# A change to a kernel

A Trainium2 kernel in raw Bass for eight cores. Each change is traced through the code before it is run; then its result is given, and at the end why.

## The inputs

The reference program's inputs, by name, type and shape, before any split over the cores:

~~~text
L0_attn_x: float32 [16, 1024, 256]
L0_attn_W_ret: float32 [256, 256]
L0_attn_b_ret: float32 [256]
L0_attn_ln1_scale: float32 [256]
L0_attn_ln1_bias: float32 [256]
L0_attn_W1: float32 [256, 1024]
L0_attn_b1: float32 [1024]
L0_attn_W2: float32 [1024, 256]
L0_attn_b2: float32 [256]
L0_attn_ln2_scale: float32 [256]
L0_attn_ln2_bias: float32 [256]
L0_ffn_W_fc: float32 [1024, 256]
L0_ffn_ln_w: float32 [1024]
L0_ffn_ln_b: float32 [1024]
L0_ffn_W_proj: float32 [256, 1024]
~~~

## The kernel

This version passes the check below. Parts that the changes do not touch are left out, as marked.

~~~python
from contextlib import ExitStack
import concourse.bass as bass
from concourse import mybir
F32 = mybir.dt.float32
F16 = mybir.dt.float16
U32 = mybir.dt.uint32
ALU = mybir.AluOpType
ACT = mybir.ActivationFunctionType
AX_X = mybir.AxisListType.X
P = 128
H = 256
F = 1024
KC = H // P
FC = F // P
TILES = 4
TOK = TILES * P
HALF = 512
NG = 4
# ... lines 19 to 25 stand in the diff
EPS = 1e-5
COLUMNS, _next = {}, 0
for _name, _width in (("b_ret", KC), ("s1", KC), ("bias1", KC), ("b1", FC), ("ln_w", FC), ("ln_b", FC)):
    COLUMNS[_name] = (_next, _next + _width)
    _next += _width
N_COLUMNS = _next
ROWS = ("s1", "bias1", "b2", "s2", "bias2")
S_RET, S_W1, S_W1_RAW, S_B1, S_BIAS1, S_W2, S_LNW, S_LNB = range(8)
S_GELU = S_W1_RAW
X0T_AT, GATES_AT, STAT1_AT, RET_AT, X2T_AT = 1, 3, 2, 5, 6
VARIANCE_AT, STATX_AT = 4, 2
XHAT_AT = 2
X0T0_AT, GATES0_AT, STATX0_AT = 3, 4, 7
# ... lines 39 to 45 stand in the diff
CENTRE_AT, OUT_AT = 2, {2: (4, 6), 3: (4, None)}
PARTS_AT = 5
def preln_retention_ffn_ternary_kernel(nc, x, W_ret, W1, W2, W_fcT, W_projT, columns, b_rows, out):
    B, S, _ = x.shape
    BLOCKS = B * S // TOK
    assert S == 2 * TOK and BLOCKS == 4
    LAST = BLOCKS - 1
    X1_BY_VECTOR = (0,)
    TAIL = range(1, BLOCKS)
    x_flat = x.rearrange("b s d -> (b s) d")
    out_flat = out.rearrange("b s d -> (b s) d")
    with ExitStack() as ctx:
        def sb(name, shape, dt=F32):
            return ctx.enter_context(nc.sbuf_tensor(name, shape, dt))
        def sem(name):
            return ctx.enter_context(nc.semaphore(name))
        wret_hi, wret_lo = sb("wret_hi", [P, KC, H], F16), sb("wret_lo", [P, KC, H], F16)
        w1_hi, w1_lo = sb("w1_hi", [P, KC, F], F16), sb("w1_lo", [P, KC, F], F16)
        w2_hi, w2_lo = sb("w2_hi", [P, FC, H], F16), sb("w2_lo", [P, FC, H], F16)
        qfc = sb("qfc", [P, KC, F], F16)
        qproj = sb("qproj", [P, FC, H], F16)
        wret_raw, w1_raw = sb("wret_raw", [P, KC, H]), sb("w1_raw", [P, KC, F])
        wfc_raw, wproj_raw = sb("wfc_raw", [P, KC, F]), sb("wproj_raw", [P, FC, H])
# ... lines 69 to 72 left out
        def column(name):
            return cols[:, slice(*COLUMNS[name])]
# ... lines 75 to 80 left out
        abs_sum = sb("abs_sum", [P, 2])
# ... lines 82 to 84 left out
        sq_sum, sq_all = sb("sq_sum", [P, 8]), sb("sq_all", [P, 8])
# ... lines 86 to 90 left out
        x_in, x_bias = sb("x_in", [P, 2, TILES, H]), sb("x_bias", [P, 2, TILES, H])
        x0, hs, xhat = sb("x0", [P, TILES, H]), sb("hs", [P, TILES, H]), sb("xhat", [P, TILES, H])
# ... lines 93 to 99 left out
        xhT_hi, xhT_lo = sb("xhT_hi", [P, KC, TOK], F16), sb("xhT_lo", [P, KC, TOK], F16)
# ... lines 101 to 113 left out
        parts = wret_raw[:].rearrange("p c n -> p (c n)").bitcast(F16).rearrange("p (c m) -> p c m", m=P)
# ... lines 115 to 124 left out
        acc = [ctx.enter_context(nc.psum_tensor(f"acc{j}", [P, 2, H], F32)) for j in range(2)]
        ring = [ctx.enter_context(nc.psum_tensor(f"ring{j}", [P, HALF], F32)) for j in range(NG)]
        front = [ctx.enter_context(nc.psum_tensor(f"front{j}", [P, HALF], F32)) for j in range(2)]
        b1_sums, w2_sums, abs_sums_all = acc[1][:, 0, 0:FC], acc[1][:, 0, FC:FC + 3], acc[0][:, 0, 0:2]
        loaded = {n: sem(f"loaded_{n}") for n in ("W_ret", "W1", "W2", "W_fc", "W_proj", "cols", "rows")}
        constants = sem("constants")
        sums_ret, sums_w1, sums_w2, sums_abs = (sem(n) for n in ("sums_ret", "sums_w1", "sums_w2", "sums_abs"))
        squares_w1 = sem("squares_w1")
        totals_ret, totals_w1, totals_w2, totals_abs = (
            sem(n) for n in ("totals_ret", "totals_w1", "totals_w2", "totals_abs"))
        dve_setup = sem("dve_setup")
        ret_scaled, w1_scaled, w2_scaled = sem("ret_scaled"), sem("w1_scaled"), sem("w2_scaled")
# ... lines 137 to 152 left out
        x0_ready, xbias_ready = sem("x0_ready"), sem("xbias_ready")
        x0_transposed, x0_hi, x0_lo = sem("x0_transposed"), sem("x0_hi"), sem("x0_lo")
        gates_ready, tanh_ready, scan_ready = sem("gates_ready"), sem("tanh_ready"), sem("scan_ready")
        ret_back, hs_ready = sem("ret_back"), sem("hs_ready")
        xhat_first = sem("xhat_first")
        xhat_ready, hmul_done, hres_ready = sem("xhat_ready"), sem("hmul_done"), sem("hres_ready")
        xh_transposed, xh_hi, xh_lo = sem("xh_transposed"), sem("xh_hi"), sem("xh_lo")
        up1, gelu1, g1_hi, g1_lo = sem("up1"), sem("gelu1"), sem("g1_hi"), sem("g1_lo")
        down1, z_ready = sem("down1"), sem("z_ready")
        zn_done, zmul_done, z_shifted, x1_ready = (sem(n) for n in ("zn_done", "zmul_done", "z_shifted", "x1_ready"))
        x2_ready, x1b_ready, gback_ready = sem("x2_ready"), sem("x1b_ready"), sem("gback_ready")
        x2_transposed, x2_hi, x2_lo = sem("x2_transposed"), sem("x2_hi"), sem("x2_lo")
        up2, gelu2 = sem("up2"), sem("gelu2")
        g2_hi, g2_lo, squared = sem("g2_hi"), sem("g2_lo"), sem("squared")
        g_started, g_added, sq_added = sem("g_started"), sem("g_added"), sem("sq_added")
        g_totals, sq_totals, g_means, g_diff = (
            sem(n) for n in ("g_totals", "sq_totals", "g_means", "g_diff"))
        down2, centred, y_ready = sem("down2"), sem("centred"), sem("y_ready")
        moved = sem("moved")
        x0_first = sem("x0_first")
# ... lines 173 to 180 stand in the diff
            return {1: STAT1_FIRST_AT, LAST: STAT1_LATE_AT}.get(k, STAT1_AT)
        def store_tiles(b):
            return 1 if b == LAST else 2
        def x2t_at(k):
            return X2T_FIRST_AT if k == 1 else X2T_AT
        def statx_at(k):
            return {0: STATX0_AT, 1: STATX1_AT}.get(k, STATX_AT)
        def early(k):
            return EARLY if k in (1, LAST) else 0
        def runs(b):
            return 0 <= b < BLOCKS
        def loads_of(b):
            return 16 * (b // 2) if b % 2 == 0 else 16 * (b // 2 + 1)
        @block.sync
        def _(sp):
            def tokens(flat, b, first=0, tiles=TILES):
                return flat[b * TOK + first * P:b * TOK + (first + tiles) * P, :].rearrange("(t p) d -> p t d", p=P)
            def load(b):
                sp.dma_start(x_in[:, b % 2], tokens(x_flat, b)).then_inc(x_loaded[b % 2], 16)
            def weight(dst, src, name):
# ... lines 201 to 207 stand in the diff
            weight(wfc_raw[:], W_fcT, "W_fc")
            sp.dma_start(rows[:].rearrange("p n d -> p (n d)"), b_rows.partition_broadcast(P))\
                .then_inc(loaded["rows"], 16)
            weight(wproj_raw[:], W_projT, "W_proj")
            for k in range(-1, BLOCKS + 2):
                if runs(k + 3) and runs(k + 1):
                    sp.wait_ge(xbias_ready, nth(k + 1, 1, 1))
                    load(k + 3)
                if runs(k - 2):
                    b = k - 2
                    step = store_tiles(b)
                    for t in range(0, TILES, step):
                        sp.wait_ge(y_ready, nth(b, TILES, t + step))
                        sp.dma_start(tokens(out_flat, b, t, step), y[:, b % 2, t:t + step])\
# ... lines 222 to 225 left out
        def _(pool):
# ... lines 227 to 230 left out
            pool.affine_select(out=ident[:], in_=ident[:], compare_op=ALU.not_equal, fill=1.0,
                               base=0, pattern=[[-1, P]], channel_multiplier=1).then_inc(constants, 1)
            pool.memset(expo[:], -0.5).then_inc(constants, 1)
            pool.memset(halves[:], 0.5).then_inc(constants, 1)
            pool.wait_ge(constants, 6)
            def inverse_root(n, b):
                pool.wait_ge(st_ready[n], nth(b, 1, 1))
                pool.tensor_tensor(rstd[n][:], var_eps[n][:], expo[:], ALU.pow).then_inc(rs_done[n], 1)
                pool.wait_ge(rs_done[n], nth(b, 1, 1))
            def normalise(dst, src, n, done, first=0):
                for t in range(first, TILES):
                    last = pool.tensor_scalar(dst[:, t], src[:, t], neg_mean[n][:, t:t + 1],
                                              rstd[n][:, t:t + 1], ALU.add, ALU.mult)
                last.then_inc(done, 1)
# ... lines 245 to 253 stand in the diff
                    .then_inc(w1_lo_rest, 1)
            def gate_roots(b):
                inverse_root("g", b)
                pool.tensor_scalar(g_back[:], rstd["g"][:], gate_back[:, 0:1], None, ALU.mult)\
                    .then_inc(gback_ready, 1)
            def add_bias(b):
                pool.tensor_tensor(x_bias[:, b % 2], x_in[:, b % 2], over_tiles(bias2_row), ALU.add)\
                    .then_inc(xbias_ready, 1)
            def add_square(b, c):
                pool.wait_ge(squared, nth(b, FC, c + 1))
                if c > 1:
                    pool.wait_ge(sq_added, nth(b, FC - 1, c - 1))
                total = g_sum[b % 2][:, 1]
# ... lines 267 to 272 stand in the diff
                pool.tensor_tensor(h_res[:, b % 2], xhat[:], over_tiles(s1_row), ALU.mult).then_inc(hmul_done, 1)
                pool.wait_ge(hmul_done, nth(b, 1, 1))
                pool.tensor_tensor(h_res[:, b % 2], h_res[:, b % 2], over_tiles(hbias_row), ALU.add)\
                    .then_inc(hres_ready, 1)
            def x2_out(b):
                inverse_root("1", b)
                normalise(x2, x1_of[b], "1", x2_ready)
            def add_row(b):
                pool.wait_ge(x2_ready, nth(b, 1, 1))
                if b == 0:
                    pool.wait_ge(ternary_rows_ready, 2)
                pool.tensor_tensor(x1_of[b], x1_of[b], over_tiles(bp_row), ALU.add).then_inc(x1b_ready, 1)
            def zero_and_picks():
                pool.wait_ge(wret_lo_done, 1)
# ... lines 287 to 292 left out
            def z_normalised(k):
                inverse_root("z", k)
                normalise(x1_of[k], z, "z", zn_done)
# ... lines 296 to 301 left out
            def hidden_normalised(b):
                inverse_root("h", b)
                normalise(xhat, hs, "h", xhat_ready)
            def next_x(b):
                inverse_root("x", b)
                normalise(x0, x_in[:, b % 2], "x", x0_ready)
# ... lines 308 to 311 left out
            def first_layers():
# ... lines 313 to 315 left out
                inverse_root("z", 0)
# ... lines 317 to 336 left out
            def second_layers():
# ... lines 338 to 342 left out
                    if c == 4:
                        z_to_x1(LAST)
                for c in range(1, FC):
                    add_square(2, c)
                    if c == 2:
                        gate_roots(1)
                    if c == 3:
                        x2_out(LAST)
                for c in range(1, FC):
                    add_square(LAST, c)
                    if c == 1:
                        gate_roots(2)
                    if c == 3:
                        add_row(LAST)
# ... lines 357 to 370 stand in the diff
            pool.wait_ge(xhat_first, 1)
            residual(0)
            first_layers()
# ... lines 374 to 379 stand in the diff
            def high_parts(b, dst, transposed, done):
                for m in range(KC):
                    act.wait_ge(transposed, nth(b, KC, m + 1))
                    act.activation(dst[:, m], front[m][:], ACT.Copy).then_inc(done, 1)
            def gates_tanh(b):
                for m in range(KC):
                    act.wait_ge(gates_ready, nth(b, KC, m + 1))
                    act.activation(tanh[:, m], front[m][:], ACT.Tanh, bias=bret_half[:, m:m + 1],
                                   scale=ret_scale[:, 0:1]).then_inc(tanh_ready, 1)
            def abs_sums(n):
                act.wait_ge(loaded[("W_fc", "W_proj")[n]], 16)
                act.activation(scratch[n], (wfc_raw, wproj_raw)[n][:].rearrange("p c d -> p (c d)"), ACT.Abs,
                               accum_out=abs_sum[:, n:n + 1]).then_inc(sums_abs, 1)
            def below(n):
# ... lines 394 to 399 left out
            def w2_high(half):
                cut = slice(half * FC // 2, (half + 1) * FC // 2)
                act.activation(w2_hi[:, cut], w2_raw[:, cut], ACT.Copy, scale=part_inv[:, S_W2:S_W2 + 1])\
                    .then_inc(w2_hi_done, 1)
            def gelu_second(b, c):
                g = ring[c % NG]
                act.wait_ge(up2, nth(b, FC, c + 1))
                act.activation(g[:], g[:], ACT.Gelu, scale=1.0 / NORM_SCALE).then_inc(gelu2, 1)
            def squares(b, c):
# ... lines 409 to 417 left out
                act.activation(dst, ring[c % NG][:], ACT.Square).then_inc(squared, 1)
            def start_sum(b):
                if b >= 2:
                    act.wait_ge(g_totals, nth(b - 2, 1, 1))
                act.activation(g_sum[b % 2][:, 0], ring[0][:], ACT.Copy).then_inc(g_started, 1)
# ... lines 423 to 428 left out
                                   acc[j][:].rearrange("p t d -> p (t d)"), ACT.Copy).then_inc(moved, 1)
            def gelu_and_high(k, c):
                g = ring[c % NG]
                act.wait_ge(up1, nth(k, FC, c + 1))
                act.activation(g[:], g[:], ACT.Gelu_apprx_tanh, bias=b1_full[:, c:c + 1],
                               scale=w1_scale[:, 0:1]).then_inc(gelu1, 1)
                act.wait_ge(gelu1, nth(k, FC, c + 1))
                act.activation(g1T_hi[:, c], g[:], ACT.Copy, scale=part_inv[:, S_GELU:S_GELU + 1])\
                    .then_inc(g1_hi, 1)
            def step(k):
                for c in range(FC):
                    if runs(k):
                        gelu_and_high(k, c)
                    if k == 0 and c == 0:
# ... lines 443 to 449 stand in the diff
                    if c == x2t_at(k) and k in (1, 2):
                        high_parts(k - 1, x2T[(k - 1) % 2][0], x2_transposed, x2_hi)
                for c in range(FC):
                    if k == 1:
                        second(k - 1, c)
                    if c == (XHAT_AT if k == 1 else 0) and runs(k + 1):
                        high_parts(k + 1, xhT_hi, xh_transposed, xh_hi)
            def second(b, c):
                gelu_second(b, c)
                act.wait_ge(gelu2, nth(b, FC, c + 1))
                act.activation(g2T_hi[:, c], ring[c % NG][:], ACT.Copy, scale=gate_col[:, c:c + 1])\
                    .then_inc(g2_hi, 1)
                squares(b, c)
                if c == 0:
                    start_sum(b)
            def second_layers():
                for b in TAIL:
                    for c in range(FC):
                        second(b, c)
                        if c == 0 and b > 1:
                            product_out(b - 1)
                        if c == X2T_SECOND_AT.get(b):
                            high_parts(b + 1, x2T[(b + 1) % 2][0], x2_transposed, x2_hi)
            act.wait_ge(loaded["W_ret"], 16)
            act.activation(square[:, 0], wret_raw[:].rearrange("p c n -> p (c n)"), ACT.Square,
                           accum_out=sq_sum[:, S_RET:S_RET + 1]).then_inc(sums_ret, 1)
            act.wait_ge(ret_scaled, 1)
# ... lines 477 to 488 stand in the diff
            act.wait_ge(w1_scaled, 2)
# ... lines 490 to 498 stand in the diff
            for k in range(BLOCKS):
                step(k)
            second_layers()
        @block.vector
        def _(dve):
            count = [0]
            def go(instruction):
                count[0] += 1
                instruction.then_inc(dve_setup, 1)
            def settle():
                dve.wait_ge(dve_setup, count[0])
            def link(instruction):
                go(instruction)
                settle()
            def small_columns():
                dve.wait_ge(loaded["cols"], 16)
                for n, name in enumerate(("b1", "bias1", "ln_w", "ln_b")):
                    go(dve.tensor_reduce(out=small[:, n:n + 1], in_=column(name), axis=AX_X, op=ALU.max,
                                         apply_absolute_value=True))
                go(dve.tensor_tensor(s1_sq[:], column("s1"), column("s1"), ALU.mult))
                link(dve.tensor_scalar(bret_half[:], column("b_ret"), 0.5, None, ALU.mult))
                go(dve.tensor_tensor(sq_sum[:, S_B1:S_BIAS1 + 1], small[:, 0:2], small[:, 0:2], ALU.mult))
                link(dve.tensor_tensor(sq_sum[:, S_LNW:S_LNB + 1], small[:, 2:4], small[:, 2:4], ALU.mult))
# ... lines 522 to 531 left out
            def retention_scale():
                dve.wait_ge(totals_ret, 1)
                power_roots(slice(S_RET, S_RET + 1), ring[0][:, 0:1])
                powers(slice(S_RET, S_RET + 1), ret_scaled, 1)
                dve.tensor_scalar(ret_scale[:], pow2[:, S_RET:S_RET + 1], 0.5 / (NORM_SCALE * PART_SCALE), None,
                                  ALU.mult).then_inc(ret_scaled, 1)
            def retention_low():
                dve.wait_ge(wret_hi_done, 1)
                dve.scalar_tensor_tensor(wret_lo[:], wret_raw[:], part_inv[:, S_RET:S_RET + 1], wret_hi[:],
                                         ALU.mult, ALU.subtract).then_inc(wret_lo_done, 1)
            def w1_squares():
                dve.wait_ge(sums_w1, KC)
                link(dve.tensor_tensor(w1s_sq[:], w1_sq[:], s1_sq[:], ALU.mult))
                for n, src in ((S_W1, w1s_sq), (S_W1_RAW, w1_sq)):
                    dve.tensor_reduce(out=sq_sum[:, n:n + 1], in_=src[:], axis=AX_X, op=ALU.add)\
                        .then_inc(squares_w1, 1)
            def w1_root():
                dve.wait_ge(totals_w1, 1)
                power_roots(slice(S_W1, S_W1 + 1), ring[2][:, 0:1])
            def w1_scales():
                powers(slice(S_W1, S_W1 + 1), w1_scaled, 1)
                dve.tensor_scalar(w1_inv[:], column("s1"), part_inv[:, S_W1:S_W1 + 1], None, ALU.mult)\
                    .then_inc(w1_scaled, 1)
                link(dve.tensor_scalar(w1_scale[:], pow2[:, S_W1:S_W1 + 1], 1.0 / (NORM_SCALE * PART_SCALE), None,
                                       ALU.mult))
            def w1_low():
                dve.wait_ge(w1_hi_done, 1)
                dve.scalar_tensor_tensor(w1_lo[:, 0], w1_raw[:, 0], w1_inv[:, 0:1], w1_hi[:, 0],
                                         ALU.mult, ALU.subtract).then_inc(w1_lo_done, 1)
            def hidden_sums():
                go(dve.tensor_copy(sq_all[:, S_W1_RAW:S_BIAS1 + 1], ring[2][:, 1:4]))
                go(dve.tensor_copy(w1s_total[:], ring[2][:, 0:1]))
            def hidden_scales():
                dve.wait_ge(totals_w2, 1)
                gelu_sq = sq_all[:, S_GELU:S_GELU + 1]
                settle()
                go(dve.tensor_copy(sq_all[:, S_W2:S_LNB + 1], w2_sums))
                link(dve.tensor_tensor(gelu_sq, gelu_sq, sq_all[:, S_BIAS1:S_BIAS1 + 1], ALU.mult))
                link(dve.tensor_scalar(gelu_sq, gelu_sq, float(KC), sq_all[:, S_B1:S_B1 + 1], ALU.mult, ALU.add))
                link(dve.scalar_tensor_tensor(gelu_sq, w1s_total[:], float(H), gelu_sq, ALU.mult, ALU.add))
                power_roots(slice(S_GELU, S_LNB + 1), sq_all[:, S_GELU:S_LNB + 1])
                powers(slice(S_GELU, S_LNB + 1), w2_scaled, 1)
                dve.wait_ge(b1_products, 1)
                dve.tensor_tensor(b1_full[:], b1_sums, column("b1"), ALU.add).then_inc(b1_ready, 1)
            def thresholds():
                dve.wait_ge(totals_abs, 1)
                dve.tensor_scalar(thr[:], abs_sums_all, 0.5 / (H * F), 0.5e-6, ALU.mult, ALU.add)\
                    .then_inc(abs_read, 1)
                dve.wait_ge(abs_read, 1)
                dve.tensor_scalar(nthr[:], thr[:], -1.0, None, ALU.mult).then_inc(nthr_ready, 1)
# ... lines 582 to 590 left out
            def w2_low(half):
                dve.wait_ge(w2_hi_done, half + 1)
                cut = slice(half * FC // 2, (half + 1) * FC // 2)
                dve.scalar_tensor_tensor(w2_lo[:, cut], w2_raw[:, cut], part_inv[:, S_W2:S_W2 + 1], w2_hi[:, cut],
                                         ALU.mult, ALU.subtract).then_inc(w2_lo_done, 1)
            def bias_rows():
                dve.wait_ge(loaded["rows"], 16)
                dve.tensor_scalar(s1_row, s1_row, 1.0 / NORM_SCALE, None, ALU.mult).then_inc(rows_ready, 1)
                dve.tensor_tensor(hbias_row, hbias_row, b2_row, ALU.add).then_inc(rows_ready, 1)
            def ternary(n, half):
                raw, dst = ((wfc_raw, qfc), (wproj_raw, qproj))[n]
                cut = slice(half * raw.shape[1] // 2, (half + 1) * raw.shape[1] // 2)
                flat, flat_dst = (t[:, cut].rearrange("p c d -> p (c d)") for t in (raw, dst))
                dve.wait_ge(below_done[n], 1)
                dve.scalar_tensor_tensor(flat_dst, flat, thr[:, n:n + 1], scratch[n][:, half * F:(half + 1) * F],
# ... lines 606 to 648 left out
            def moments_x(b):
                dve.wait_ge(x_loaded[b % 2], loads_of(b))
                moments("x", x_in[:, b % 2])
            def aggregate_x(b):
                if b > 0:
                    dve.wait_ge(x0_ready, nth(b - 1, 1, 1))
                aggregate("x", b, NORM_SCALE ** -2, EPS * NORM_SCALE ** -2)
            def normalise(b, dst, src, n, done, tiles=TILES):
                dve.wait_ge(rs_done[n], nth(b, 1, 1))
                for t in range(tiles):
                    last = dve.tensor_scalar(dst[:, t], src[:, t], neg_mean[n][:, t:t + 1],
                                             rstd[n][:, t:t + 1], ALU.add, ALU.mult)
                last.then_inc(done, 1)
# ... lines 662 to 665 left out
            def scan(b, chunks=range(KC)):
                for m in chunks:
                    dve.wait_ge(tanh_ready, nth(b, KC, m + 1))
                    dve.tensor_tensor_scan(ret[:, b % 2, m], halves[:], tanh[:, m],
                                           -2.0 if b % 2 == 0 else ret[:, 0, m, TOK - 1:TOK],
                                           ALU.mult, ALU.add).then_inc(scan_ready, 1)
            def residual_in(b):
                for j in range(2):
                    dve.wait_ge(ret_back, nth(b, 2, j + 1))
                    dve.scalar_tensor_tensor(hs[:, 2 * j:2 * j + 2].rearrange("p t d -> p (t d)"),
                                             front[j][:], NORM_SCALE / 4,
                                             x0[:, 2 * j:2 * j + 2].rearrange("p t d -> p (t d)"),
                                             ALU.mult, ALU.add).then_inc(hs_ready, 1)
                dve.wait_ge(hs_ready, nth(b, 2, 2))
                statistics("h", b, hs, NORM_SCALE ** -2, EPS)
            def gate_means(b):
                dve.wait_ge(g_totals, nth(b, 1, 1))
                dve.tensor_scalar(neg_mean_g[:], front[0][:, 0:TILES], -1.0 / F, None, ALU.mult).then_inc(g_means, 1)
                dve.wait_ge(g_means, nth(b, 2, 1))
                dve.tensor_tensor(mean2[:], neg_mean_g[:], neg_mean_g[:], ALU.mult).then_inc(g_means, 1)
            def centre(b, first=0, tiles=TILES):
                if first == 0:
                    dve.wait_ge(g_means, nth(b, 2, 2))
# ... lines 689 to 702 left out
            def variance_g(b):
                dve.wait_ge(sq_totals, nth(b, 1, 1))
                dve.wait_ge(g_means, nth(b, 2, 2))
                dve.scalar_tensor_tensor(mean_sq[:], front[1][:, 0:TILES], 1.0 / F, mean2[:], ALU.mult, ALU.subtract)\
# ... lines 707 to 716 left out
            def add_gates(b, c):
# ... lines 718 to 723 left out
                dve.tensor_tensor(total, ring[c % NG][:], total, ALU.add).then_inc(g_added, 1)
            def low_gates(b, c):
# ... lines 726 to 729 left out
                dve.scalar_tensor_tensor(g2T_lo[:, c], ring[c % NG][:], gate_col[:, c:c + 1],
# ... lines 731 to 777 left out
                finish_out(LAST - 1, 1)
                gate_means(LAST)
                centre(LAST, 0, 1)
                variance_g(LAST)
                centre(LAST, 1, TILES - 1)
                for j in range(2):
                    finish_out(LAST, j)
            def step(k):
                if k == 2:
                    finish(k - 2)
                for c in range(FC):
                    if runs(k):
                        dve.wait_ge(g1_hi, nth(k, FC, c + 1))
                        dve.scalar_tensor_tensor(g1T_lo[:, c], ring[c % NG][:], part_inv[:, S_GELU:S_GELU + 1],
# ... lines 792 to 798 stand in the diff
                    if c == statx_at(k) and runs(k + 2):
                        moments_x(k + 2)
                        aggregate_x(k + 2)
                    if k == 1 and c == X1_FIRST_AT:
                        first_normalised(k - 1)
                    if c == stat1_at(k) and runs(k - 1):
                        statistics_1(k - 1)
                    for part in setup_parts.get((k, c), ()):
                        part()
                    if c == RET_AT and runs(k + 1):
                        residual_in(k + 1)
                    if c == x2t_at(k) and k in (1, 2):
                        low_parts(k - 1, *x2T[(k - 1) % 2], x2_hi, x2_lo)
                if k in (0, 2):
                    low_parts(k + 1, xhT_hi, xhT_lo, xh_hi, xh_lo)
                first_out(k)
                if k == 1:
                    statistics_z(k)
                    for c in range(FC):
                        low_gates(k - 1, c)
                        if c > 0:
                            add_gates(k - 1, c)
                        if c == XHAT_AT:
                            low_parts(k + 1, xhT_hi, xhT_lo, xh_hi, xh_lo)
                            three_parts()
                        if c == PARTS_AT:
                            copy_parts()
                    ternary_rows()
                if k == 2:
                    for j in range(2):
# ... lines 829 to 861 stand in the diff
        @block.tensor
        def _(pe):
            def keep_warm(n, bank=acc[0][:].rearrange("p t d -> p (t d)")):
                for j in range(n):
                    pe.matmul(bank, warm[:, 0:P], warm[:], start=True, stop=True)
            def transposes(src, done):
                for m in range(KC):
                    for t in range(TILES):
                        last = pe.transpose(front[m][:, t * P:(t + 1) * P], src[:, t, m * P:(m + 1) * P], ident[:])
                    last.then_inc(done, 1)
            def over_partitions(dst, src, done):
                pe.matmul(dst, ones[:], src, start=True, stop=True).then_inc(done, 1)
            def bias_products(c0, c1):
                for c in range(c0, c1):
# ... lines 876 to 894 left out
            def retention_back(b):
                for m in range(KC):
                    pe.wait_ge(scan_ready, nth(b, KC, m + 1))
                    for t in range(TILES):
                        if m == 0 and t == TILES // 2:
                            pe.wait_ge(tanh_ready, nth(b, KC, KC))
                        mm = pe.transpose(front[t // 2][:, (t % 2) * H + m * P:(t % 2) * H + (m + 1) * P],
                                          ret[:, b % 2, m, t * P:(t + 1) * P], ident[:])
                        if m == KC - 1 and t % 2:
                            mm.then_inc(ret_back, 1)
# ... lines 905 to 911 left out
            def up_first(k, c):
                cols_c = slice(c * P, (c + 1) * P)
# ... lines 914 to 917 left out
                for kc in range(KC):
                    if c == 0:
                        pe.wait_ge(xh_hi, nth(k, KC, kc + 1))
                        if k == 0:
                            pe.wait_ge((w1_lo_done, w1_lo_rest)[kc], 1)
                    products(ring[c % NG][:], ((w1_hi[:, kc, cols_c], xhT_hi[:, kc]),
                                               (w1_lo[:, kc, cols_c], xhT_hi[:, kc])), first=kc == 0, last=False)
                for kc in range(KC):
                    if c == 0:
                        pe.wait_ge(xh_lo, nth(k, KC, kc + 1))
                    mm = products(ring[c % NG][:], ((w1_hi[:, kc, cols_c], xhT_lo[:, kc]),),
                                  first=False, last=kc == KC - 1)
                mm.then_inc(up1, 1)
            def down_first(k, c):
                pe.wait_ge(g1_lo, nth(k, FC, c + 1))
                for t in range(TILES):
                    toks = slice(t * P, (t + 1) * P)
# ... lines 935 to 940 left out
            def up_second(b, c):
# ... lines 942 to 947 left out
                products(ring[c % NG][:], [
# ... lines 949 to 956 left out
            def down_second(b, c):
                pe.wait_ge(g2_lo, nth(b, FC, c + 1))
                for t in range(TILES):
                    toks = slice(t * P, (t + 1) * P)
                    mm = products(acc[t // 2][:, t % 2], ((g2T_hi[:, c, toks], qproj[:, c]),
                                                          (g2T_lo[:, c, toks], qproj[:, c])),
                                  first=c == 0 and t % 2 == 0, last=c == FC - 1, skip_group_check=True)
                if c == FC - 1:
                    mm.then_inc(down2, 1)
            def part_products():
                pe.wait_ge(xh_lo, nth(2, KC, KC))
                pe.wait_ge(parts_ready, 2)
                for c in range(FC):
                    last = pe.matmul(front[0][:, 0:H], parts[:, c], qproj[:, c], start=(c == 0), stop=(c == FC - 1))
                last.then_inc(part_sums, 1)
            def part_rows_out():
                pe.wait_ge(picks_ready, 2)
                pe.wait_ge(parts_copied, 1)
# ... lines 975 to 990 stand in the diff
                            pe.wait_ge(w2_lo_done, 1 + (c - LAG) // (FC // 2))
                        down_first(k, c - LAG)
                    if c == 0 and k == 2:
                        pe.wait_ge(ternary_rows_ready, 2)
                        totals(k - 2, 0)
# ... lines 996 to 1006 stand in the diff
                        if k == 2:
                            pe.wait_ge(g_diff, nth(k - 2, 1, 1))
                        retention_back(k + 1)
                    if c == x2t_at(k) and k in (1, 2):
                        pe.wait_ge(hs_ready, nth(k + 1, 2, 2))
                        pe.wait_ge(x2_ready, nth(k - 1, 1, 1))
                        transposes(x2, x2_transposed)
                    if k == 0 and c == FC + LAG - 1:
                        pe.wait_ge(xhat_ready, nth(1, 1, 1))
                        transposes(xhat, xh_transposed)
                    if k == 2 and c == FC + LAG - 2:
                        pe.wait_ge(x2_lo, nth(1, KC, KC))
                        pe.wait_ge(xhat_ready, nth(3, 1, 1))
                        transposes(xhat, xh_transposed)
# ... lines 1021 to 1026 left out
                if k == 1:
                    for c in range(early(k), FC + LAG2):
# ... lines 1029 to 1037 left out
                        if c == XHAT_AT:
                            pe.wait_ge(xhat_ready, nth(k + 1, 1, 1))
                            transposes(xhat, xh_transposed)
# ... lines 1041 to 1060 left out
                        up_second(b, c)
                    if n >= LAG2:
                        if n == len(chunks) + LAG2 - 1:
                            pe.wait_ge(g_diff, nth(LAST - 1, 1, 1))
                            totals(LAST, 1)
                        down_second(done, c_done)
                    if n < len(chunks) and c == X2T_SECOND_AT.get(b):
                        if b == 2:
                            pe.wait_ge(g_diff, nth(b - 1, 1, 1))
                        pe.wait_ge(x2_ready, nth(b + 1, 1, 1))
                        transposes(x2, x2_transposed)
                totals(LAST, 0)
            pe.wait_ge(constants, 1)
            keep_warm(WARM_START)
# ... lines 1075 to 1105 stand in the diff
CORES = 8
AS_THEY_ARE = ("L0_attn_W_ret", "L0_attn_W1", "L0_attn_W2")
TRANSPOSED = ("L0_ffn_W_fc", "L0_ffn_W_proj")
AS_COLUMNS = ("L0_attn_b_ret", "L0_attn_ln1_scale", "L0_attn_ln1_bias", "L0_attn_b1", "L0_ffn_ln_w", "L0_ffn_ln_b")
AS_ROWS = ("L0_attn_ln1_scale", "L0_attn_ln1_bias", "L0_attn_b2", "L0_attn_ln2_scale", "L0_attn_ln2_bias")
def kernel(**inputs):
    import numpy as np
    import concourse.bacc as bacc
    from concourse.bass_utils import run_bass_kernel_spmd
    x = np.asarray(inputs["L0_attn_x"])
    per_core = x.shape[0] // CORES
    shared = {name: np.ascontiguousarray(inputs[name]) for name in AS_THEY_ARE}
    shared |= {name: np.ascontiguousarray(np.asarray(inputs[name]).T) for name in TRANSPOSED}
    shared["columns"] = np.ascontiguousarray(
# ... lines 1120 to 1129 left out
~~~

## The check

Each version is built for the chip and then run in the instruction-level simulator with its race detector on. The run must end, and the outputs must be finite and agree with the reference within bounds. A version can fail by a data race, a semaphore race, a deadlock, NaN or inf, wrong values, a read of memory that it has not written, or a refusal by the build. The simulator fills memory that was never written with NaN and refuses most reads of bytes that still belong to an earlier tile.

## Change 1, to the kernel above

~~~diff
--- before.py
+++ after.py
@@ -19,7 +19,7 @@
 LAG, LAG2 = 3, 3
 EARLY, EARLY1 = 2, 1
 SQ = 3
-WARM_START, WARM_X0, WARM_PARTS, WARM_RET, WARM_SUMS, WARM_XHAT = 11, 9, 5, 7, 2, 2
+WARM_START, WARM_PARTS, WARM_SCAN, WARM_RET, WARM_XHAT = 16, 6, 4, 8, 2
 NORM_SCALE = 2.0 ** 10
 PART_SCALE = 2.0 ** 14
 GATE_SCALE = 2.0 ** 6
@@ -39,7 +39,7 @@
 X1_FIRST_AT, STAT1_FIRST_AT, STATX1_AT, X2T_FIRST_AT = 2, 3, 7, 7
 STAT1_LATE_AT = 5
 BIAS_FIRST = 2
-BELOW_AT = (1, 5)
+BELOW_AT = (2, 6)
 BY_VECTOR = 3
 STAT1_LAST_AT = 1
 X2T_SECOND_AT = {1: 3, 2: 7}
@@ -173,8 +173,6 @@
         block = ctx.enter_context(nc.Block())
         def nth(b, per, n):
             return b * per + n
-        def x0t_at(k):
-            return X0T0_AT if k == 0 else X0T_AT
         def gates_at(k):
             return GATES0_AT if k == 0 else GATES_AT
         def stat1_at(k):
@@ -201,7 +199,6 @@
                 sp.dma_start(dst, src.rearrange("(c p) d -> p c d", p=P)).then_inc(loaded[name], 16)
             for j in range(2):
                 sp.dma_start(x_in[:, 0, 2 * j:2 * j + 2], tokens(x_flat, 0, 2 * j, 2)).then_inc(x_first[j], 16)
-            weight(wret_raw[:], W_ret, "W_ret")
             weight(w1_raw[:], W1, "W1")
             load(1)
             weight(w2_raw, W2, "W2")
@@ -245,9 +242,14 @@
             def over_tiles(row):
                 return row[:, None, :].to_broadcast([P, TILES, H])
             def w1_low(half):
+                w1_low_product(half)
+                w1_low_difference(half)
+            def w1_low_product(half):
                 cut = slice(half * F // 2, (half + 1) * F // 2)
                 pool.tensor_scalar(w1_product[:, cut], w1_raw[:, 1, cut], w1_inv[:, 1:2], None, ALU.mult)\
                     .then_inc(w1_product_done, 1)
+            def w1_low_difference(half):
+                cut = slice(half * F // 2, (half + 1) * F // 2)
                 pool.wait_ge(w1_product_done, half + 1)
                 pool.wait_ge(w1_hi_done, KC)
                 pool.tensor_tensor(w1_lo[:, 1, cut], w1_product[:, cut], w1_hi[:, 1, cut], ALU.subtract)\
@@ -267,6 +269,8 @@
                 pool.tensor_tensor(total, total, square[:, (c - 1) % SQ], ALU.add).then_inc(sq_added, 1)
             def first_bias(b):
                 pool.wait_ge(st_ready["x"], nth(b, 1, 1))
+                if b == 1:
+                    pool.wait_ge(x0_first, 2)
                 add_bias(b)
             def residual(b):
                 pool.wait_ge(xhat_ready, nth(b, 1, 1))
@@ -357,14 +361,16 @@
                 gate_roots(LAST)
             inverse_root("x", 0)
             normalise(x0, x_in[:, 0], "x", x0_ready, BY_VECTOR)
+            inverse_root("h", 0)
+            normalise(xhat, hs, "h", xhat_ready, BY_VECTOR)
             pool.wait_ge(w1_scaled, 2)
             pool.wait_ge(sums_w1, KC)
             w1_low(0)
-            inverse_root("h", 0)
-            normalise(xhat, hs, "h", xhat_ready, BY_VECTOR)
-            w1_low(1)
+            w1_low_product(1)
             inverse_root("x", 1)
-            normalise(x0, x_in[:, 1], "x", x0_ready)
+            pool.wait_ge(hs_ready, 2)
+            normalise(x0, x_in[:, 1], "x", x0_ready, BY_VECTOR)
+            w1_low_difference(1)
             pool.wait_ge(loaded["rows"], 16)
             add_bias(0)
             pool.wait_ge(rows_ready, 2)
@@ -374,6 +380,7 @@
             second_layers()
         @block.scalar
         def _(act):
+            act.dma_start(wret_raw[:], W_ret.rearrange("(c p) d -> p c d", p=P)).then_inc(loaded["W_ret"], 16)
             act.dma_start(cols[:], columns).then_inc(loaded["cols"], 16)
             act.wait_ge(constants, 2)
             act.activation(warm_act[:], ones[:, 0:1], ACT.Gelu_apprx_tanh)
@@ -443,7 +450,7 @@
                         w2_high(1)
                     if k == 0 and c in BELOW_AT:
                         below(BELOW_AT.index(c))
-                    if c == x0t_at(k) and runs(k + 1):
+                    if c == X0T_AT and runs(k + 1):
                         high_parts(k + 1, x0T_hi, x0_transposed, x0_hi)
                     if c == gates_at(k) and runs(k + 1):
                         gates_tanh(k + 1)
@@ -477,12 +484,12 @@
             act.activation(wret_hi[:], wret_raw[:], ACT.Copy, scale=part_inv[:, S_RET:S_RET + 1])\
                 .then_inc(wret_hi_done, 1)
             high_parts(0, x0T_hi, x0_transposed, x0_hi)
+            act.wait_ge(ret_scaled, 2)
+            gates_tanh(0)
             act.wait_ge(loaded["W1"], 16)
             for kc in range(KC):
                 act.activation(w1_junk[:, kc], w1_raw[:, kc], ACT.Square, accum_out=w1_sq[:, kc:kc + 1])\
                     .then_inc(sums_w1, 1)
-            act.wait_ge(ret_scaled, 2)
-            gates_tanh(0)
             act.wait_ge(loaded["W2"], 16)
             act.activation(w2_junk, w2_raw.rearrange("p c n -> p (c n)"), ACT.Square,
                            accum_out=sq_sum[:, S_W2:S_W2 + 1]).then_inc(sums_w2, 1)
@@ -490,9 +497,9 @@
             for kc in range(KC):
                 act.activation(w1_hi[:, kc], w1_raw[:, kc], ACT.Copy, scale=w1_inv[:, kc:kc + 1])\
                     .then_inc(w1_hi_done, 1)
+            high_parts(0, xhT_hi, xh_transposed, xh_hi)
             for n in range(2):
                 abs_sums(n)
-            high_parts(0, xhT_hi, xh_transposed, xh_hi)
             act.wait_ge(w2_scaled, 1)
             w2_high(0)
             act.wait_ge(b1_ready, 1)
@@ -792,7 +799,7 @@
                                                  g1T_hi[:, c], ALU.mult, ALU.subtract).then_inc(g1_lo, 1)
                     if c == VARIANCE_AT and k == 2:
                         variance_g(k - 2)
-                    if c == x0t_at(k) and runs(k + 1):
+                    if c == X0T_AT and runs(k + 1):
                         low_parts(k + 1, x0T_hi, x0T_lo, x0_hi, x0_lo)
                     if c == gates_at(k) and runs(k + 1):
                         scan(k + 1)
@@ -829,33 +836,33 @@
                         finish_out(k - 2, j)
                 if k != 1:
                     statistics_z(k)
-            small_columns()
             for j in range(2):
                 dve.wait_ge(x_first[j], 16)
                 for t in (2 * j, 2 * j + 1):
                     last = dve.bn_stats(bn["x"][:, t], x_in[:, 0, t])
             last.then_inc(bn_done["x"], 1)
             aggregate_x(0)
+            small_columns()
+            normalise(0, x0, x_in[:, 0], "x", x0_first, BY_VECTOR)
             retention_scale()
-            normalise(0, x0, x_in[:, 0], "x", x0_first, BY_VECTOR)
             retention_low()
             low_parts(0, x0T_hi, x0T_lo, x0_hi, x0_lo)
+            scan(0)
+            residual_in(0)
+            w1_squares()
+            w1_root()
+            w1_scales()
+            hidden_sums()
+            normalise(0, xhat, hs, "h", xhat_first, BY_VECTOR)
+            w1_low()
             moments_x(1)
-            w1_squares()
-            scan(0, (0,))
-            w1_root()
-            scan(0, (1,))
-            w1_scales()
-            residual_in(0)
-            hidden_sums()
-            w1_low()
-            normalise(0, xhat, hs, "h", xhat_first, BY_VECTOR)
-            hidden_scales()
             low_parts(0, xhT_hi, xhT_lo, xh_hi, xh_lo)
             aggregate_x(1)
-            thresholds()
+            hidden_scales()
+            normalise(1, x0, x_in[:, 1], "x", x0_first, BY_VECTOR)
             w2_scales()
             w2_low(0)
+            thresholds()
             for k in range(BLOCKS):
                 step(k)
             second_layers()
@@ -975,16 +982,27 @@
                 pe.matmul(front[1][:, 0:H], pick_cs, part_rows, start=True, stop=True)
                 pe.matmul(front[1][:, H:2 * H], pick_bp, part_rows, start=True, stop=True)\
                     .then_inc(part_totals, 1)
+            def next_x0(k):
+                if k == 2:
+                    pe.wait_ge(g_means, nth(k - 2, 2, 1))
+                if k == 0:
+                    pe.wait_ge(x0_first, 2)
+                pe.wait_ge(x0_ready, nth(k + 1, 1, 1))
+                transposes(x0, x0_transposed)
             def starts_early(k):
                 return k == 2
             def step(k):
                 for c in range(FC + LAG):
                     if c < FC and runs(k) and not (c < EARLY1 and starts_early(k)):
                         up_first(k, c)
+                    if k == 0 and c == X0T0_AT:
+                        next_x0(k)
                     if c >= LAG and runs(k):
                         if c == LAG and k == 2:
                             pe.wait_ge(centred, nth(k - 2, 1, 1))
                         if k == 0 and c == LAG:
+                            pe.wait_ge(sums_abs, 2)
+                            over_partitions(abs_sums_all, abs_sum[:], totals_abs)
                             pe.wait_ge(b1_ready, 1)
                             pe.wait_ge(abs_read, 1)
                         if k == 0 and (c - LAG) % (FC // 2) == 0:
@@ -996,11 +1014,8 @@
                     if c == VARIANCE_AT and k == 2:
                         pe.wait_ge(tanh_ready, nth(k + 1, KC, KC))
                         totals(k - 2, 1)
-                    if c == x0t_at(k) and runs(k + 1):
-                        if k == 2:
-                            pe.wait_ge(g_means, nth(k - 2, 2, 1))
-                        pe.wait_ge(x0_ready, nth(k + 1, 1, 1))
-                        transposes(x0, x0_transposed)
+                    if c == X0T_AT and k in (1, 2):
+                        next_x0(k)
                     if c == gates_at(k) and runs(k + 1):
                         gates(k + 1)
                     if c == RET_AT and runs(k + 1):
@@ -1075,31 +1090,28 @@
             pe.wait_ge(constants, 6)
             pe.wait_ge(sums_ret, 1)
             over_partitions(ring[0][:, 0:1], sq_sum[:, S_RET:S_RET + 1], totals_ret)
-            keep_warm(WARM_X0)
             pe.wait_ge(x0_first, 1)
             pe.wait_ge(x0_ready, 1)
             transposes(x0, x0_transposed)
             keep_warm(WARM_PARTS)
             pe.wait_ge(wret_lo_done, 1)
             gates(0)
-            pe.wait_ge(squares_w1, 2)
-            over_partitions(ring[2][:, 0:4], sq_sum[:, S_W1:S_BIAS1 + 1], totals_w1)
+            keep_warm(WARM_SCAN)
+            retention_back(0)
             pe.wait_ge(loaded["W1"], 16)
             pe.wait_ge(loaded["cols"], 16)
             bias_products(0, BIAS_FIRST)
-            retention_back(0)
+            pe.wait_ge(squares_w1, 2)
+            over_partitions(ring[2][:, 0:4], sq_sum[:, S_W1:S_BIAS1 + 1], totals_w1)
             for c in range(BIAS_FIRST, FC, 3):
                 keep_warm(WARM_RET)
                 bias_products(c, c + 3)
             pe.wait_ge(sums_w2, 1)
             over_partitions(w2_sums, sq_sum[:, S_W2:S_LNB + 1], totals_w2)
-            keep_warm(WARM_SUMS)
             pe.wait_ge(xhat_first, 1)
             pe.wait_ge(xhat_ready, 1)
             transposes(xhat, xh_transposed)
             keep_warm(WARM_XHAT)
-            pe.wait_ge(sums_abs, 2)
-            over_partitions(abs_sums_all, abs_sum[:], totals_abs)
             for k in range(BLOCKS):
                 step(k)
             second_layers()
~~~

### Trace

1. Hunks, in order.
- The warm-up constants change: WARM_X0 and WARM_SUMS go, WARM_SCAN comes. BELOW_AT becomes (2, 6) and `x0t_at` goes.
- `W_ret` moves from the SP queue to the ACT queue.
- Pool's `w1_low` is split into product and difference. `first_bias(1)` gains `x0_first >= 2`. Pool's setup is reordered, and its block 1 `x0` covers tile 3 only, after `hs_ready >= 2`.
- ACT and DVE use X0T_AT = 1 at every k. ACT's `gates_tanh(0)` moves before the W1 squares, and `high_parts(0, xhT_hi)` before `abs_sums`.
- DVE's setup is reordered and gains `normalise(1, x0, ...)` on tiles 0 to 2.
- PE gains `next_x0`, called for k = 0 at c = 3 before the down product. The absolute totals move into step 0 at c = LAG = 3. `retention_back(0)` moves ahead of the bias products and the W1 totals.

2. Removed names. WARM_X0 has its only printed use deleted, and WARM_SUMS likewise. The printed uses of `x0t_at` on ACT, DVE and PE are all replaced. X0T0_AT = 3 remains defined. Nothing printed is left undefined.

3. W_ret. The ACT queue issues it with `.then_inc(loaded["W_ret"], 16)`, and the old issue is gone, so the total is 16. ACT waits 16 before reading. DVE reads `wret_raw` in `retention_low` after `wret_hi_done`, which follows that wait. It is a plain load from ACT, which the DMA page of the Trainium skill permits.

4. Are all bytes of block 1's `x0` written once? DVE writes tiles 0, 1, 2 (`range(tiles)` with BY_VECTOR = 3). Pool writes tile 3 (`range(first, TILES)`). PE waits `x0_first >= 2` and `x0_ready >= 2`. `x0_first` goes to 1 for block 0 and 2 for block 1, both from DVE. `x0_ready` goes to 1 and 2, both from Pool. Each wait has one meaning.

5. Can the new writes hit block 0's `x0` while it is read? Readers are PE's `transposes(x0)` and DVE's `residual_in(0)`. For Pool, `pool.wait_ge(hs_ready, 2)` follows both residual instructions. Those follow `ret_back`, which PE raises after its transposes. DVE itself waits `hs_ready >= 2` inside `residual_in(0)`. Both writers are closed.

6. Statistics of x. `aggregate_x(1)` waits `x0_ready >= 1`, so Pool has finished with block 0's `neg_mean`; DVE's own use came before its wait for `hs_ready >= 2` in `residual_in(0)`, which covers it. DVE's new normalise waits `rs_done["x"] >= 2`, from `inverse_root("x", 1)`. The next overwrite, `aggregate_x(2)` at step 0, c = 7, waits `x0_ready >= 2` and lies behind DVE's own reads and its later wait for `abs_read` in `thresholds`. Pool rewrites `rstd["x"]` only after `st_ready["x"]` reaches 3, which is later on DVE.

7. Can `load(3)` overwrite `x_in[:, 1]` under DVE's new read? SP waits `xbias_ready >= 2`, and `add_bias(1)` now follows `pool.wait_ge(x0_first, 2)`. That closes the new reader. For `x_in[:, 0]`, `add_bias(0)` follows `inverse_root("x", 1)`, whose `st_ready` comes after DVE's normalise of block 0.

8. Dependencies of the early setup.
- DVE: retention scale and low, x0T low, `scan(0)`, `residual_in(0)`, `w1_squares`.
- ACT: x0T high, `ret_scaled >= 2`, `gates_tanh(0)`, W1 squares.
- PE: `gates(0)`, `retention_back(0)`, bias products for 2 columns, `squares_w1 >= 2`.
PE delivers `ret_back` before it waits for the squares, so `residual_in(0)` finishes and `w1_squares` gets `sums_w1 = 2` from ACT. No cycle. `bret_half` comes from `small_columns`, still before `ret_scaled`. S_B1 and S_LNW of `sq_sum` are also written there, before `squares_w1`, and PE reads both groups after that wait.

9. Hidden phase. Pool does `inverse_root("h", 0)` once `residual_in(0)` ends and writes tile 3 of `xhat`; DVE writes tiles 0 to 2 after `w1_scales`. PE transposes after `xhat_first` and `xhat_ready`, having passed `sums_w2`, which ACT gives before it needs `w1_scaled`. ACT then makes `w1_hi` and `xh_hi`, and DVE makes `xh_lo` and `aggregate_x(1)`. Pool's two W1 products and first difference need `w1_scaled` and `w1_hi_done = 2`, both earlier. Then it gives `rs_done["x"] = 2`. DVE's normalise can end.

10. With `hidden_scales` now after `xh_lo`, PE may start `up_first(0, 0..3)` on ring[0] to ring[3] while DVE works there. DVE reads `w2_sums` and `b1_sums`, both in acc[1]; `hidden_sums`, which reads ring[2], still precedes the `xh_lo` that PE awaits. PE writes acc[1] next in `down_first`, after `b1_ready`. No bank is shared meanwhile.

11. Step 0 and the absolute totals. At c = 3 PE runs `up_first(0, 3)`, then `next_x0(0)`, then waits `sums_abs >= 2` and writes acc[0][:, 0, 0:2]. DVE's `thresholds` now follows `w2_low(0)`; that needs `w2_hi_done = 1`, from ACT's `w2_high(0)` after `w2_scaled`. `next_x0(0)` needs only signals DVE gives before `thresholds`. PE then waits `abs_read` before `down_first(0, 0)` reuses acc[0]. The warm-up matmuls into acc[0] are earlier on PE. This chain ends.

12. ACT at c = 1 waits `x0_transposed >= 3`, which PE raises only at its c = 3. Does PE need ACT's c = 1 or later first? The ring has four banks, so chunks 0 to 3 need no reuse; lines 914 to 917 are not printed. PE's first down product needs only `g1_lo = 1`, from c = 0. DVE at c = 1 waits `x0_hi`, then follows. At c = 4, `gates(1)` comes after `down_first(0, 1)`, needing `g1_lo = 2`; DVE gives it at c = 1 before its low parts. No cycle appears.

13. Front banks. `next_x0(0)` writes front[0] and front[1]; their last readers are ACT's and DVE's xhT parts. PE has waited `xh_hi` and `xh_lo` up to KC in `up_first(0, 0)`. x0T_hi and x0T_lo are rewritten after `gates(0)` finished, since `gates_tanh(0)` waited for it and `scan(0)` follows. Closed.

14. BELOW_AT (2, 6). ACT's `below(0)` needs the thresholds, available by step 11. A DVE ternary part could wait on `below_done`; its places are not printed. Even one at c = 1 needs only `up_first(0, 2)`, which is free of DVE's progress there. One at c = 5 needs up chunk 6, whose bank needs `g1_lo = 3`, and `retention_back(1)`, whose scan was at c = 4. Both are already met.

15. The second W1 difference comes after `x0_ready = 2`, but it waits `w1_product_done >= 2` and `w1_hi_done >= 2`. Its consumer's wait for chunk 4 is in the lines left out. The overlays of `w1_junk`, `w1_product` and `scratch` are not printed either, so moving `gates_tanh(0)` and the difference against them cannot be settled fully.

16. Weighing. No printed line gives a fault. The riskiest new access is DVE's read of `x_in[:, 1]` and write of `x0` for block 1. The read is closed by `pool.wait_ge(x0_first, 2)` in `first_bias`, and PE's use by the same wait in `next_x0`. The remaining doubt is an unseen overlay or schedule. The forecast is a pass.

Verdict before the run: it passes the check (chance of passing: 79 in 100).

### Result

The version passed the check. It also gave the right result on a Trainium2 chip.

## Why change 1 passed

A near version failed with a data race:

~~~text
PsumBankConflict: PSUM bank conflict (core 0): DVE READ(ring2) and the earlier PE WRITE(ring2) both use PSUM bank 4, partitions 0-31, and nothing orders them: the earlier instruction is PE instruction #117 and engine DVE is only synchronized with PE instructions through #97.
Prior Instruction I-1690 :  PE Matmult out=[dt.float32@ring2_set:[[512, 128], [1, 512]]] in=[dt.float16@xhT_lo_set+512:[[1024, 128], [1, 512]], dt.float16@w1_hi_set+1280:[[2048, 128], [1, 128]]] start_tensor_calc=False stop_tensor_calc=True tile_size=(128, 128) tile_position=(0, 0)  update:S[up1]++1
[cut]
~~~

From that version to this one:

~~~diff
--- before.py
+++ after.py
@@ -853,4 +853,5 @@
             w1_root()
             w1_scales()
+            hidden_sums()
             normalise(0, xhat, hs, "h", xhat_first, BY_VECTOR)
             w1_low()
@@ -858,5 +859,4 @@
             low_parts(0, xhT_hi, xhT_lo, xh_hi, xh_lo)
             aggregate_x(1)
-            hidden_sums()
             hidden_scales()
             normalise(1, x0, x_in[:, 1], "x", x0_first, BY_VECTOR)
~~~

The change pulls the `xhat` phase forward, so PE's first up products come soon after DVE's setup reads. The risky bank is ring[2]. `over_partitions(ring[2][:, 0:4], ...)` leaves the W1 totals there, `hidden_sums()` reads columns 0 to 3, and `up_first(0, 2)` overwrites the bank.

What keeps it right is the place of `hidden_sums()`: after `w1_scales()` and before `low_parts(0, xhT_hi, xhT_lo, xh_hi, xh_lo)`. PE waits for `xh_lo` at `nth(0, KC, 1)` and `nth(0, KC, 2)`, that is 1 and 2, inside `up_first(0, 0)`. So every write of chunk 2 follows the reads.

The near version placed the call after `low_parts` and `aggregate_x(1)`. PE then held both `xh_lo` counts and could reach chunk 2 with the reads outstanding. The message names that pair: a DVE read of ring2 against a PE write with `w1_hi_set+1280`, which is 1024 + 256, so kc = 1, c = 2, updating `up1`. DVE was synchronized with PE only through #97, and the write is #117.

The rule is in the message: both engines use one PSUM bank and nothing orders them. The PSUM page of the Trainium skill also calls such overlap a hardware error. The near version on a chip: not run.

The trace in hindsight. The forecast was right. Step 10 decided it: `hidden_sums` "still precedes the `xh_lo` that PE awaits". Step 16 nevertheless ranked block 1's `x_in` and `x0` accesses as riskiest; the near run points to ring[2].

Step 11 is false in "needs only signals DVE gives before `thresholds`": `next_x0(0)` also waits for `x0_ready` at 2, which Pool gives. Pool's printed waits before it do not depend on `thresholds`, so the chain still ends.

Step 12 is false in "needs only `g1_lo = 1`": the printed code also waits for `sums_abs` at 2 and for `b1_ready`, `abs_read` and `w2_lo_done` at 1. ACT gives the first and DVE the other three before their step 0, so no cycle follows.

Step 14 is false in "needs only `up_first(0, 2)`": ACT reaches `below(0)` at c = 2 after its c = 1 `high_parts`, which wait for `x0_transposed` 3 and 4, raised at PE's c = 3.

Steps 12, 14 and 15 rested partly on left-out lines (ring reuse, ternary places, overlays); the result settles those doubts for this version.

To carry over. When setup work is reordered around a reused PSUM bank, check that each read of the old contents stands, on its engine, before the increment that lets TensorE reach its next write of that bank.
